# A change to a kernel

A Trainium2 kernel in Tile. Each change is traced through the code before it is run; then its result is given, and at the end why.

## The inputs

The reference program's inputs, by name, type and shape:

~~~text
x: float32 [1, 4096, 512]
ctx_1024: float32 [1, 3202, 512]
itok_BxS2_4_31999: int32 [1, 3202]
ctxb_2048x64: float32 [1, 3202, 64]
L0_xattn_A: float32 [64, 64]
L0_xattn_Bmat: float32 [512, 64]
L0_xattn_Cmat: float32 [64, 512]
L0_xattn_W_in: float32 [512, 512]
L0_xattn_b_in: float32 [512]
L0_xattn_W_qkv: float32 [1536, 512]
L0_xattn_b_qkv: float32 [1536]
L0_xattn_W_o: float32 [512, 512]
L0_xattn_b_o: float32 [512]
L0_xattn_W_prog: float32 [512, 64]
L0_xattn_b_prog: float32 [512]
L0_xattn_g1: float32 [512]
L0_xattn_beta1: float32 [512]
L0_xattn_g2: float32 [512]
L0_xattn_beta2: float32 [512]
~~~

## The kernel

This version passes the check below. Parts that the changes do not touch are left out, as marked.

~~~python
from contextlib import ExitStack
import concourse.bass as bass
import concourse.tile as tile
from concourse import mybir
from concourse.masks import make_identity
from concourse._compat import with_exitstack
F32 = mybir.dt.float32
BF16 = mybir.dt.bfloat16
I32 = mybir.dt.int32
AF = mybir.ActivationFunctionType
ALU = mybir.AluOpType
AX = mybir.AxisListType
PSUM = bass.MemoryType.PSUM
DRAM = bass.MemoryType.DRAM
T, S2, H, NH, HD, NS = 4096, 3202, 512, 8, 64, 64
P = 128
NC = H // P
NCH = 26
CK = 124
NDC = NCH // 2
GC = 4
QB = 512
NQB = T // QB
NT = QB // P
QU = QB // 2
LAG = 3
EPS = 1e-5
L = 16
WARM = 8
NCK = T // L // 2
TOL = 2.0**-21
def keys(c):
    return CK if c < GC else CK - 1
def key0(c):
    return c * (CK - 1) + min(c, GC)
@with_exitstack
def xattn_ssm_kernel(
    ctx: ExitStack,
    tc: tile.TileContext,
    x: bass.AP,
    ctx_in: bass.AP,
    ctxb: bass.AP,
    at: bass.AP,
    bmat: bass.AP,
    cmat: bass.AP,
    w_in: bass.AP,
    b_in: bass.AP,
    wqkv_t: bass.AP,
    b_qkv: bass.AP,
    wo_t: bass.AP,
    b_o: bass.AP,
    wprog_t: bass.AP,
    b_prog: bass.AP,
    g1: bass.AP,
    beta1: bass.AP,
    g2: bass.AP,
    beta2: bass.AP,
    out: bass.AP,
):
    nc = tc.nc
    dram = ctx.enter_context(tc.tile_pool(name="dram", bufs=1, space=DRAM))
    x1d = dram.tile([T, H], F32, name="x1d")
    kd = dram.tile([NC, NDC, P, 2 * CK], F32, name="kd")
    vd = dram.tile([NC, NDC, CK, 2, P], F32, name="vd")
    const = ctx.enter_context(tc.tile_pool(name="const", bufs=1))
    u = const.tile([P, L, NCK], F32, name="u")
    ident = const.tile([P, P], F32, name="ident")
    make_identity(nc, ident)
    ones = const.tile([P, HD], F32, name="ones")
    nc.vector.memset(ones, 1.0)
    neg_half = const.tile([P, 1], F32, name="neg_half")
    nc.gpsimd.memset(neg_half, -0.5)
    g1s = const.tile([P, NC], F32, name="g1s")
    be1s = const.tile([P, NC], F32, name="be1s")
# ... lines 75 to 82 stand in the diff
    modb = const.tile([P, H], F32, name="modb")
    a_t = const.tile([P, P], F32, name="a_t")
    nc.vector.memset(a_t, 0.0)
    actx = ctx.enter_context(ExitStack())
    kv = actx.enter_context(tc.tile_pool(name="kv", bufs=1))
    wq = kv.tile([P, NC, H], F32, name="wq")
    wo = kv.tile([P, NC, H], F32, name="wo")
    ln = actx.enter_context(tc.tile_pool(name="ln", bufs=2))
    def normalize(xt, n, name, later=False):
        st = ln.tile([P, nc.vector.BN_STATS_DIM], F32, tag="st", name=f"st_{name}")
        nc.vector.bn_stats(st[:n], xt[:n])
        mv = ln.tile([P, nc.vector.BN_AGGR_DIM], F32, tag="mv", name=f"mv_{name}")
        nc.vector.bn_aggr(mv[:n], st[:n])
        ve = ln.tile([P, 1], F32, tag="ve", name=f"ve_{name}")
        nc.gpsimd.tensor_scalar(ve[:n], mv[:n, 1:2], EPS, None, ALU.add)
        rstd = ln.tile([P, 1], F32, tag="rstd", name=f"rstd_{name}")
        nc.gpsimd.tensor_tensor(rstd[:n], ve[:n], neg_half[:n], ALU.pow)
        nmr = ln.tile([P, 1], F32, tag="nmr", name=f"nmr_{name}")
        nc.gpsimd.tensor_scalar(
            nmr[:n], mv[:n, 0:1], rstd[:n], -1.0, ALU.mult, ALU.mult
        )
        def scaled():
            xh = ln.tile([P, H], F32, tag="xh", name=f"xh_{name}")
            nc.scalar.activation(
                xh[:n], xt[:n], AF.Identity, bias=nmr[:n], scale=rstd[:n]
            )
            return xh
        return scaled if later else scaled()
    def transposes(pool, tag, xh, n, name):
        tp = pool.tile([P, NC, P], F32, tag=tag, name=f"tp_{name}")
        for c in range(NC):
            nc.tensor.transpose(
# ... lines 115 to 296 stand in the diff
            xn = xnp.tile([P, NC, QU], F32, tag="xn", name=f"xn_{Q}_{half}")
            xns.append(xn)
            for t in range(NT // 2):
                r = Q * QB + half * QU + t * P
                xt = xp_.tile([P, H], F32, tag="x", name=f"x_{r}", bufs=3)
                nc.sync.dma_start(xt, x[r : r + P, :])
                yield False
                scaled = normalize(xt, P, f"x{r}", later=True)
                yield False
                yield False
                xh = scaled()
                yield False
                tp = transposes(ps_m, "m", xh, P, f"x{r}")
                yield True
                nc.scalar.copy(xn[:, :, t * P : (t + 1) * P], tp)
                yield False
                yield False
        for hp in range(NC):
            pq = ps_m.tile([P, 512], F32, tag="m", name=f"pq_{Q}_{hp}")
            for half in range(2):
                for i in range(NC):
                    nc.tensor.matmul(
                        pq[:, half * QU : (half + 1) * QU],
                        wq[:, i, hp * P : (hp + 1) * P],
                        xns[half][:, i, :],
                        start=(i == 0),
                        stop=(i == NC - 1),
                    )
            yield True
            t = qp.tile([P, QB], F32, tag="q", name=f"q_{Q}_{hp}")
            nc.scalar.activation(
                t, pq, AF.Identity, bias=bias[:, hp : hp + 1], scale=HD**-0.5
# ... lines 329 to 334 stand in the diff
        for b in range(2):
            for a in range(2):
                r = slice(a * HD, (a + 1) * HD)
                nc.tensor.matmul(
                    s[:n, a, b, :],
                    kts[(*w["at"][:2], c)][r, b * n : (b + 1) * n],
                    q[r],
                    start=True,
                    stop=True,
                )
        t = sp_.tile([CK, 2, 2, QU], F32, tag="s", name=f"p_{w['name']}_{c}")
        w["s"][c] = t
        w["ps"] = s
        nc.scalar.copy(t[:n], s[:n])
    def running(w, c):
        n, s = keys(2 * c), w["ps"]
        if c == 0:
            w["top"] = w["s"][0]
            return
        before = w["top"]
        if c == 1:
            w["top"] = accp.tile([CK, 2, 2, QU], F32, tag="top", name=f"top_{w['name']}")
        nc.vector.tensor_tensor(w["top"][:n], s[:n], before[:n], ALU.max)
    def maximum(w):
        m = small.tile([P, 2, 2], F32, tag="m", name=f"m_{w['name']}")
        tps = []
        for t in range(2):
            tp = ps_m.tile([P, 2, 2, CK], F32, tag="m", name=f"tt_{w['name']}_{t}")
            tps.append(tp)
            for a in range(2):
                for b in range(2):
                    nc.tensor.transpose(
                        tp[:, a, b, :],
                        w["top"][:, a, b, t * P : (t + 1) * P],
                        ident[:CK, :CK],
                    )
        yield
        for t in range(2):
            nc.vector.tensor_reduce(
                m[:, t, :], tps[t].rearrange("p a b k -> p a (b k)"), AX.X, ALU.max
            )
        yield
        mb = ps_b.tile([P, 2, QU], F32, tag="b", name=f"mb_{w['name']}")
        w["mb"] = mb
        for t in range(2):
            for a in range(2):
                nc.tensor.transpose(
                    mb[:CK, a, t * P : (t + 1) * P],
                    m[:, t, a : a + 1].to_broadcast([P, CK]),
                    ident,
                )
    def subtract(w, c):
        n, t = keys(2 * c), w["s"][c]
        nc.vector.tensor_tensor(
            t[:n],
            t[:n],
            w["mb"][:n].unsqueeze(2).to_broadcast([n, 2, 2, QU]),
            ALU.subtract,
        )
    def weights(w, c):
        n, t = keys(2 * c), w["s"][c]
        nc.scalar.activation(t[:n], t[:n], AF.Exp)
        if w["last"] and c in PE_SUMS:
            return
        before = w.get("acc")
        if before is None:
            w["acc"] = t
            return
        if c == 1:
            w["acc"] = accp.tile([CK, 2, 2, QU], F32, tag="acc", name=f"acc_{w['name']}")
        nc.gpsimd.tensor_tensor(w["acc"][:n], t[:n], before[:n], ALU.add)
    def product(w, c):
        n, t = keys(2 * c), w["s"].pop(c)
        if c == 0:
            w["po"] = ps_o.tile([P, 2, QU], F32, tag="o", name=f"po_{w['name']}")
        for b in range(2):
            for a in range(2):
                nc.tensor.matmul(
                    w["po"][a * HD : (a + 1) * HD, 0, :],
                    vts[(*w["at"][:2], c)][:n, b, a * HD : (a + 1) * HD],
                    t[:n, a, b, :],
                    start=(c == 0 and b == 0),
                    stop=(c == NDC - 1 and b == 1),
                )
        if w["last"] and c in PE_SUMS:
            if c == PE_SUMS[0]:
                w["pd"] = ps_m.tile([P, 512], F32, tag="m", name=f"pd_{w['name']}")
            sums(w["pd"], t, n, c == PE_SUMS[0], False)
    def sums(pd, t, n, start, stop):
        for b in range(2):
            for a in range(2):
                nc.tensor.matmul(
                    pd[a * HD : (a + 1) * HD, :QU],
                    ones[:n],
# ... lines 429 to 432 left out
    def finish_last(w):
        Q, hp, half = w["at"]
        o = o_t[Q, hp][:, half * QU : (half + 1) * QU]
        nc.scalar.copy(o, w["po"][:, 0, :])
        sums(w["pd"], w["acc"], CK, False, True)
        rd = op.tile([P, QU], F32, tag="rd", name="rd_last", bufs=1)
# ... lines 439 to 442 left out
        nc.vector.tensor_tensor(o, o, rd, ALU.mult)
    def finish(w):
        Q, hp, half = w["at"]
        name = w["name"]
        if half == 0:
            o_t[Q, hp] = op.tile([P, QB], F32, tag="o", name=f"o_{Q}_{hp}")
        o = o_t[Q, hp][:, half * QU : (half + 1) * QU]
        nc.scalar.copy(o, w["po"][:, 0, :])
        acc = w["acc"]
        both = accp.tile([CK, 2, QU], F32, tag="both", name=f"both_{name}", bufs=1)
        nc.gpsimd.tensor_tensor(both, acc[:, :, 0, :], acc[:, :, 1, :], ALU.add)
        yield False
        yield False
        pd = ps_m.tile([P, 2, 2, CK], F32, tag="m", name=f"pd_{name}")
        for t in range(2):
            for a in range(2):
                nc.tensor.transpose(
                    pd[:, t, a, :], both[:, a, t * P : (t + 1) * P], ident[:CK, :CK]
                )
        yield True
        rd = small.tile([P, 2, 2], F32, tag="rd", name=f"rd_{name}")
        nc.vector.tensor_reduce(rd, pd, AX.X, ALU.add)
        nc.vector.reciprocal(rd, rd)
        wide = op.tile([P, 2, 2, HD], F32, tag="rd", name=f"wide_{name}", bufs=1)
        nc.scalar.copy(wide, rd.unsqueeze(3).to_broadcast([P, 2, 2, HD]))
        yield False
        yield False
        rb = ps_m.tile([P, 512], F32, tag="m", name=f"rb_{name}")
        for t in range(2):
            nc.tensor.transpose(
                rb[:, t * P : (t + 1) * P],
                wide[:, t].rearrange("p a d -> p (a d)"),
                ident,
            )
        yield True
        nc.vector.tensor_tensor(o, o, rb[:, :QU], ALU.mult)
        yield False
    def project(Q, tiles=range(NT), pools=None):
        xp, n_x, n_t = pools or (xp_, 3, 1)
        for t in tiles:
            r = Q * QB + t * P
            xt = xp.tile([P, H], F32, tag="x", name=f"xr_{r}", bufs=n_x)
            nc.sync.dma_start(xt, x[r : r + P, :])
            yield False
            nc.gpsimd.tensor_tensor(xt, xt, rowb, ALU.add)
            pa = ps_m.tile([P, H], F32, tag="m", name=f"pa_{r}")
            for c in range(NC):
                nc.tensor.matmul(
                    pa,
                    o_t[Q, c][:, t * P : (t + 1) * P],
                    wo[:, c, :],
                    start=(c == 0),
                    stop=(c == NC - 1),
                )
            yield True
            x1 = xp.tile([P, H], F32, tag="x1", name=f"x1_{r}")
            nc.vector.tensor_tensor(x1, pa, xt, ALU.add)
            scaled = normalize(x1, P, f"y{r}", later=True)
            xs = x1
            if Q == NQB - 1:
                nc.gpsimd.tensor_tensor(xt, x1, modb, ALU.add)
                xs = xt
            yield False
            yield False
            yield False
            xh = scaled()
            yield False
            nc.sync.dma_start(x1d[r : r + P, :], xs)
            tp = transposes(ps_m, "m", xh, P, f"y{r}")
            yield True
            xn = xp.tile([P, NC, P], F32, tag="xn2", name=f"xn2_{r}", bufs=n_t)
            nc.scalar.copy(xn, tp)
            yield False
            yield False
            half, c0 = divmod(r // L, NCK)
            hs = slice(half * NS, (half + 1) * NS)
            pu = ps_m.tile([P, P], F32, tag="m", name=f"pu_{r}")
            for c in range(NC):
                nc.tensor.matmul(
                    pu[hs], wc[:, c, :], xn[:, c, :], start=(c == 0), stop=(c == NC - 1)
                )
            yield True
            nc.vector.tensor_scalar(
                u[hs, :, c0 : c0 + P // L].rearrange("s j c -> s c j"),
                pu[hs].rearrange("s (c j) -> s c j", j=L),
                bu[hs],
                None,
                ALU.add,
            )
            yield False
    kts, vts = {}, {}
    def load_k(i, c):
        Q, hp, half = units[i]
        if half == 0:
            t = kp.tile([P, 2 * CK], F32, tag="k", name=f"k_{Q}_{hp}_{c}")
            n = 2 * keys(2 * c)
            nc.sync.dma_start(t[:, :n], kd[hp, c, :, :n])
            kts[Q, hp, c] = t
    def load_v(i, c):
        Q, hp, half = units[i]
        if half == 0:
            t = kp.tile([CK, 2, P], F32, tag="v", name=f"v_{Q}_{hp}_{c}")
            n = keys(2 * c)
            nc.sync.dma_start(t[:n], vd[hp, c, :n])
            vts[Q, hp, c] = t
    units = [(Q, hp, half) for Q in range(NQB) for hp in range(NC) for half in range(2)]
    steps = [(i, c) for i in range(len(units)) for c in range(NDC)]
    AHEAD = 4
    PE_SUMS = range(2, NDC, 2)
    ws, first, rest = {}, [], []
    held = {}
    def at(k):
        if 0 <= k < len(steps):
            return ws[steps[k][0]], steps[k][1]
    def background(more=True):
        for k, g in enumerate((first, rest)):
            for again in range(2):
                if not g or not (more or held.get(k)):
                    break
                was = held.get(k)
                held[k] = next(g[0], None)
                if held[k] is None:
                    g.pop(0)
# ... lines 566 to 573 stand in the diff
        for g in range(len(steps) + NDC + LAG + 2):
            b = g - NDC - LAG
            if g + AHEAD < len(steps):
                load_k(*steps[g + AHEAD])
            if 0 <= b + AHEAD < len(steps):
                load_v(*steps[b + AHEAD])
            if g < len(steps):
                i, c = steps[g]
                Q, hp, half = units[i]
                if c == 0:
                    ws[i] = dict(
                        name=f"{Q}_{hp}_{half}", at=units[i], s={}, last=i == len(units) - 1,
                        q=qt[Q, hp][:, half * QU : (half + 1) * QU],
                    )
                    if (hp, half) == (1, 1) and Q + 1 < NQB:
                        rest.append(queries(Q + 1))
            now, prev, sub, exp, mul = at(g), at(g - 1), at(b), at(b - 1), at(b - 2)
            ends = {k: at(g - k)[0] for k in (1, 2, 3) if at(g - k) and at(g - k)[1] == NDC - 1}
            if 3 in ends and sub:
                subtract(*sub)
            if prev:
                running(*prev)
            if exp:
                weights(*exp)
            if now:
                scores(*now)
            if 3 not in ends and sub:
                subtract(*sub)
            if 2 in ends:
                next(ends[2]["max"])
            if mul:
                product(*mul)
                if mul[0]["last"] and mul[1] == NDC - 1:
                    finish_last(mul[0])
                elif mul[1] == NDC - 1:
                    first.append(finish(mul[0]))
                    if mul[0]["at"][1:] == (NC - 1, 1):
                        rest.insert(0, project(mul[0]["at"][0]))
            if 3 in ends:
                next(ends[3]["max"], None)
            background(more=1 not in ends)
            if 1 in ends:
                ends[1]["max"] = maximum(ends[1])
                next(ends[1]["max"])
        while first or rest:
            background()
    lctx.close()
    tp_ = ctx.enter_context(tc.tile_pool(name="tp_", bufs=1))
    x1r = x1d.rearrange("(v c j) o -> v j c o", v=2, j=L)
    outr = out.rearrange("(v c j) o -> v j c o", v=2, j=L)
    done = (NQB - 1) * QB // L - NCK
    rows = {}
    def fetch(v, j, c0, c1, name):
        if (v, j) not in rows or c0 == 0:
            rows[v, j] = tp_.tile([P, H], F32, tag="row", name=f"row_{name}_{v}_{j}", bufs=2 * L)
        t = rows[v, j][c0:c1]
        nc.sync.dma_start(t, x1r[v, j, c0:c1])
        if c0 == 0:
            nc.gpsimd.tensor_tensor(t, t, modb[:c1], ALU.add)
    tails = [project(NQB - 1, (t,), (tp_, NT, NT)) for t in range(NT)]
    for g in tails:
        next(g)
    for j in range(L):
        fetch(0, j, 0, NCK, "c")
        fetch(1, j, 0, done, "c")
    while tails:
        for g in list(tails):
            if next(g, None) is None:
                tails.remove(g)
    for j in range(L):
        fetch(1, j, done, NCK, "c")
    sp = tp_
    c2 = sp.tile([P, H], F32, name="c2")
    for k in (0, NS):
        nc.scalar.dma_start(c2[k : k + NS], cmat)
    a_half = sp.tile([P, P], F32, name="a_half")
    nc.vector.tensor_scalar(a_half, a_t, 0.5, None, ALU.mult)
    thp = ctx.enter_context(tc.tile_pool(name="thp", bufs=2))
    ps_z = ctx.enter_context(tc.tile_pool(name="ps_z", bufs=3, space=PSUM))
    ps_y = ctx.enter_context(tc.tile_pool(name="ps_y", bufs=3, space=PSUM))
# ... lines 654 to 656 left out
    nc.vector.tensor_copy(us[NS:, 0:1], u[:NS, L - 1, NCK - 1 :])
# ... lines 658 to 660 left out
    def move(dst, t):
        nc.vector.tensor_copy(dst[:, 1:], t[:, : NCK - 1])
        nc.vector.tensor_copy(dst[NS:, 0:1], t[:NS, NCK - 1 :])
    def sweep(first, start, name, each=None):
        banks = {}
        for j in range(first, L):
            q = j // 4
            if q not in banks:
                z = ps_z.tile([P, 4, NCK], F32, tag="z", name=f"z_{name}_{q}")
                if q:
                    nc.tensor.matmul(
                        z, a_t, u[:, 4 * q - 1 : 4 * q + 3, :], start=True, stop=True
                    )
                else:
                    nc.tensor.matmul(z[:, 0, :], a_t, us, start=True, stop=True)
                    nc.tensor.matmul(
                        z[:, 1:, :], a_t, u[:, :3, :], start=False, stop=True,
# ... lines 678 to 681 left out
            before = h[:, j - 1, :] if j > first else start
# ... lines 683 to 686 left out
            th = thp.tile([P, NCK], F32, tag="th", name=f"th_{name}_{j}")
            nc.scalar.activation(th, zj, AF.Tanh, scale=0.5)
            nc.vector.scalar_tensor_tensor(h[:, j, :], th, 1.0, zj, ALU.add, ALU.mult)
            if each is not None:
                each(j)
    def output(j, name):
        s = thp.tile([P, NCK], F32, tag="st", name=f"st_{name}_{j}")
        nc.vector.scalar_tensor_tensor(s, h[:, j, :], 0.5, u[:, j, :], ALU.mult, ALU.add)
        pys = []
        for v in range(2):
            r = slice(v * NS, (v + 1) * NS)
            py = ps_y.tile([P, H], F32, tag="y", name=f"py_{name}_{j}_{v}")
            pys.append(py)
            nc.tensor.matmul(py, s[r], c2[r], start=True, stop=True)
        for v, py in enumerate(pys):
            y = rows[v, j]
            nc.vector.tensor_tensor(y, py, y, ALU.add)
# ... lines 704 to 712 left out
    nc.vector.tensor_reduce(
        top, h[:, L - 1, :], AX.X, ALU.max, apply_absolute_value=True
    )
    nc.vector.tensor_scalar(top, top, TOL, None, ALU.mult)
# ... lines 717 to 720 left out
    nc.vector.tensor_scalar(df, df, -1.0, None, ALU.mult)
    nc.vector.tensor_scalar(df, df, top, None, ALU.is_le)
    nc.vector.tensor_tensor(ok, ok, df, ALU.mult)
    bad = sp.tile([P, 1], F32, name="bad")
    nc.vector.tensor_reduce(bad, ok, AX.X, ALU.add, negate=True)
    nc.vector.tensor_scalar(bad, bad, float(NCK), None, ALU.add)
    pbad = ps_y.tile([P, H], F32, tag="y", name="pbad")
    nc.tensor.matmul(pbad[0:1, 0:1], bad, ones[:, 0:1], start=True, stop=True)
# ... lines 729 to 743 left out
_INS = [
# ... lines 745 to 751 left out
    (_L + "b_in", _columns),
    (_L + "W_qkv", lambda a: a.T),
    (_L + "b_qkv", _columns),
    (_L + "W_o", lambda a: a.T),
    (_L + "b_o", None),
    (_L + "W_prog", lambda a: a.T),
    (_L + "b_prog", lambda a: a.reshape(1, -1)),
    (_L + "g1", _columns),
    (_L + "beta1", _columns),
    (_L + "g2", _columns),
    (_L + "beta2", _columns),
]
def kernel(**inputs):
# ... lines 765 to 767 left out
    from concourse import mybir as _mybir
    from concourse.bass_utils import run_bass_kernel_spmd as _run
    nc = _bacc.Bacc("TRN2", target_bir_lowering=False, num_devices=1)
    arrays, args = {}, []
    for name, lay in _INS:
# ... lines 773 to 775 left out
        args.append(
            nc.dram_tensor(
                f"in_{name}_dram", a.shape, _mybir.dt.from_np(a.dtype), kind="ExternalInput"
            ).ap()
        )
    args.append(nc.dram_tensor("out_dram", (T, H), F32, kind="ExternalOutput").ap())
# ... lines 782 to 784 left out
    return r.results[0]["out_dram"].reshape(1, T, H)
~~~

## The check

Each version is built for the chip and then run in the instruction-level simulator with its race detector on. The run must end, and the outputs must be finite and agree with the reference within bounds. A version can fail by a data race, a semaphore race, a deadlock, NaN or inf, wrong values, a read of memory that it has not written, or a refusal by the build. The simulator fills memory that was never written with NaN and refuses most reads of bytes that still belong to an earlier tile. Tile gives a tile its slot at its first write; tiles of one tag take their slots in the order in which the code first writes them, while other ready work may be reordered; a deadlock over slots is found when the kernel is built.

## Change 1, to the kernel above

~~~diff
--- before.py
+++ after.py
@@ -75,8 +75,6 @@
     g2s = const.tile([P, NC], F32, name="g2s")
     be2s = const.tile([P, NC], F32, name="be2s")
     bqkv = const.tile([P, 3 * NC], F32, name="bqkv")
-    for t, src in ((g1s, g1), (be1s, beta1), (g2s, g2), (be2s, beta2), (bqkv, b_qkv)):
-        nc.sync.dma_start(t, src)
     wc = const.tile([P, NC, NS], F32, name="wc")
     bu = const.tile([P, 1], F32, name="bu")
     rowb = const.tile([P, H], F32, name="rowb")
@@ -115,182 +113,11 @@
                 tp[:, c, :n], xh[:n, c * P : (c + 1) * P], ident[:n, :n]
             )
         return tp[:, :, :n]
-    prep = ExitStack()
-    kps = prep.enter_context(tc.tile_pool(name="kps", bufs=2, space=PSUM))
-    wp = prep.enter_context(tc.tile_pool(name="wkv", bufs=1))
-    cin = prep.enter_context(tc.tile_pool(name="cin", bufs=3))
-    ctp = prep.enter_context(tc.tile_pool(name="cT", bufs=2))
-    wk = wp.tile([P, NC, H], F32, name="wk")
-    wv = wp.tile([P, NC, H], F32, name="wv")
-    wsrc = wqkv_t.rearrange("(c p) o -> p c o", p=P)
-    nc.scalar.dma_start(wk, wsrc[:, :, H : 2 * H])
-    nc.scalar.dma_start(wv, wsrc[:, :, 2 * H : 3 * H])
-    nc.scalar.dma_start(wq, wsrc[:, :, 0:H])
-    nc.scalar.dma_start(wo, wo_t.rearrange("(c p) o -> p c o", p=P))
-    bias = const.tile([P, 3 * NC], F32, name="bias")
-    for k, w in ((1, wk), (2, wv), (0, wq)):
-        pb = kps.tile([P, 512], F32, tag="t", name=f"pb_{k}")
-        for o in range(NC):
-            for i in range(NC):
-                nc.tensor.matmul(
-                    pb[:, o : o + 1],
-                    w[:, i, o * P : (o + 1) * P],
-                    be1s[:, i : i + 1],
-                    start=(i == 0),
-                    stop=(i == NC - 1),
-                )
-        nc.vector.tensor_tensor(
-            bias[:, k * NC : (k + 1) * NC],
-            pb[:, :NC],
-            bqkv[:, k * NC : (k + 1) * NC],
-            ALU.add,
-        )
-        for i in range(NC):
-            nc.vector.tensor_scalar(
-                w[:, i, :], w[:, i, :], g1s[:, i : i + 1], None, ALU.mult
-            )
-    nc.vector.tensor_scalar(bias[:, :NC], bias[:, :NC], HD**-0.5, None, ALU.mult)
-    for g in range(0, NCH, GC):
-        chunks = range(g, min(g + GC, NCH))
-        k0 = key0(g)
-        n_g = sum(keys(c) for c in chunks)
-        ct = ctp.tile([P, NC, GC * CK], F32, tag="ct", name=f"ct_{g}")
-        for c in chunks:
-            n, o = keys(c), key0(c) - k0
-            xt = cin.tile([CK, H], F32, tag="cx", name=f"cx_{c}")
-            nc.sync.dma_start(xt[:n], ctx_in[key0(c) : key0(c) + n, :])
-            xh = normalize(xt, n, f"c{c}")
-            copy = nc.vector.tensor_copy if c % 2 else nc.scalar.copy
-            copy(ct[:, :, o : o + n], transposes(kps, "t", xh, n, f"c{c}"))
-            pv = kps.tile([P, 512], F32, tag="v", name=f"pv_{c}")
-            for i in range(NC):
-                nc.tensor.matmul(
-                    pv[:n, :H],
-                    ct[:, i, o : o + n],
-                    wv[:, i, :],
-                    start=(i == 0),
-                    stop=(i == NC - 1),
-                )
-            vs = cin.tile([CK, NC, P], F32, tag="vs", name=f"vs_{c}")
-            nc.scalar.copy(vs[:n], pv[:n, :H])
-            nc.sync.dma_start(
-                vd[:, c // 2, :n, c % 2, :].rearrange("h p d -> p h d"), vs[:n]
-            )
-        for hp in range(NC):
-            pk = kps.tile([P, 512], F32, tag="k", name=f"pk_{g}_{hp}", bufs=3)
-            for i in range(NC):
-                nc.tensor.matmul(
-                    pk[:, :n_g],
-                    wk[:, i, hp * P : (hp + 1) * P],
-                    ct[:, i, :n_g],
-                    start=(i == 0),
-                    stop=(i == NC - 1),
-                )
-            ks = cin.tile([P, GC * CK], F32, tag="ks", name=f"ks_{g}_{hp}")
-            nc.scalar.activation(
-                ks[:, :n_g], pk[:, :n_g], AF.Identity, bias=bias[:, NC + hp : NC + hp + 1]
-            )
-            for c in chunks[::2]:
-                n, o = 2 * keys(c), key0(c) - k0
-                nc.sync.dma_start(kd[hp, c // 2, :, :n], ks[:, o : o + n])
-    prep.close()
-    ps_m = actx.enter_context(tc.tile_pool(name="ps_m", bufs=2, space=PSUM))
-    lctx = ExitStack()
-    ps_s = lctx.enter_context(tc.tile_pool(name="ps_s", bufs=2, space=PSUM))
-    ps_b = lctx.enter_context(tc.tile_pool(name="ps_b", bufs=1, space=PSUM))
-    ps_o = lctx.enter_context(tc.tile_pool(name="ps_o", bufs=1, space=PSUM))
-    with tc.tile_pool(name="prep", bufs=1) as pp:
-        for k in (0, NS):
-            nc.scalar.dma_start(a_t[k : k + NS, k : k + NS], at)
-        win = pp.tile([P, NC, H], F32, name="win")
-        nc.scalar.dma_start(win, w_in.rearrange("(c p) i -> p c i", p=P))
-        bm = pp.tile([P, NC, NS], F32, name="bm")
-        nc.scalar.dma_start(bm, bmat.rearrange("(c p) s -> p c s", p=P))
-        bi = pp.tile([P, NC], F32, name="bi")
-        nc.scalar.dma_start(bi, b_in)
-        pb = ps_o.tile([P, 512], F32, tag="o", name="pb")
-        for c in range(NC):
-            nc.tensor.matmul(
-                pb[:NS, 0:1], bm[:, c, :], bi[:, c : c + 1], start=(c == 0), stop=False
-            )
-        for i in range(NC):
-            pw = ps_m.tile([P, 512], F32, tag="m", name=f"pw_{i}")
-            for c in range(NC):
-                nc.tensor.matmul(
-                    pw[:, :NS],
-                    win[:, c, i * P : (i + 1) * P],
-                    bm[:, c, :],
-                    start=(c == 0),
-                    stop=(c == NC - 1),
-                )
-            nc.vector.tensor_copy(wc[:, i, :], pw[:, :NS])
-        for i in range(NC):
-            nc.tensor.matmul(
-                pb[:NS, 0:1], wc[:, i, :], be2s[:, i : i + 1], start=False, stop=(i == NC - 1)
-            )
-        for k in (0, NS):
-            nc.vector.tensor_copy(bu[k : k + NS], pb[:NS, 0:1])
-        for i in range(NC):
-            nc.vector.tensor_scalar(
-                wc[:, i, :], wc[:, i, :], g2s[:, i : i + 1], None, ALU.mult
-            )
-        cb = pp.tile([CK, NCH, NS], F32, name="cb")
-        a = GC * CK
-        nc.scalar.dma_start(
-            cb[:, :GC, :], ctxb[:a, :].rearrange("(c p) d -> p c d", p=CK)
-        )
-        nc.scalar.dma_start(
-            cb[: CK - 1, GC:, :], ctxb[a:, :].rearrange("(c p) d -> p c d", p=CK - 1)
-        )
-        wp_t = pp.tile([NS, H], F32, name="wp_t")
-        nc.scalar.dma_start(wp_t, wprog_t)
-        bp = pp.tile([1, 2, H], F32, name="bp")
-        nc.scalar.dma_start(bp[:, 0, :], b_prog)
-        nc.scalar.dma_start(bp[:, 1, :], b_o.rearrange("(a h) -> a h", a=1))
-        pm = ps_m.tile([P, 512], F32, tag="m", name="pm")
-        for c in range(NCH):
-            n = keys(c)
-            nc.tensor.matmul(
-                pm[:NS, 0:1],
-                cb[:n, c, :],
-                ones[:n, 0:1],
-                start=(c == 0),
-                stop=(c == NCH - 1),
-            )
-        mean = pp.tile([NS, 1], F32, name="mean")
-        nc.vector.tensor_scalar(mean, pm[:NS, 0:1], 1.0 / S2, None, ALU.mult)
-        ones_row = pp.tile([1, P], F32, name="ones_row")
-        nc.vector.memset(ones_row, 1.0)
-        def rows(dst, k, name, terms):
-            pr = ps_m.tile([P, 512], F32, tag="m", name=f"pr_{name}")
-            for i, (left, right) in enumerate(terms):
-                nc.tensor.matmul(
-                    pr[0:1, :], left, right, start=(i == 0), stop=(i == len(terms) - 1)
-                )
-            row = pp.tile([1, H], F32, name=f"row_{name}")
-            nc.vector.tensor_tensor(row, pr[0:1, :], bp[:, k, :], ALU.add)
-            pmod = ps_m.tile([P, 512], F32, tag="m", name=f"pmod_{name}")
-            nc.tensor.matmul(pmod, ones_row, row, start=True, stop=True)
-            nc.vector.tensor_copy(dst, pmod)
-        rows(modb, 0, "mod", [(mean, wp_t)])
-        rows(
-            rowb,
-            1,
-            "o",
-            [
-                (bias[:, 2 * NC + c : 2 * NC + c + 1], wo[:, c, :])
-                for c in range(NC)
-            ],
-        )
     xp_ = actx.enter_context(tc.tile_pool(name="xp", bufs=2))
     xnp = actx.enter_context(tc.tile_pool(name="xnp", bufs=2))
     qp = actx.enter_context(tc.tile_pool(name="qp", bufs=6))
-    accp = actx.enter_context(tc.tile_pool(name="accp", bufs=2))
-    op = actx.enter_context(tc.tile_pool(name="op", bufs=6))
-    small = actx.enter_context(tc.tile_pool(name="small", bufs=2))
-    kp = lctx.enter_context(tc.tile_pool(name="kp", bufs=NDC))
-    sp_ = lctx.enter_context(tc.tile_pool(name="sp_", bufs=NDC + LAG + 4))
-    qt, o_t = {}, {}
+    ps_m = actx.enter_context(tc.tile_pool(name="ps_m", bufs=2, space=PSUM))
+    qt = {}
     def queries(Q):
         xns = []
         for half in range(2):
@@ -329,6 +156,243 @@
             )
             qt[Q, hp] = t
             yield False
+    prep = ExitStack()
+    kps = prep.enter_context(tc.tile_pool(name="kps", bufs=2, space=PSUM))
+    wp = prep.enter_context(tc.tile_pool(name="wkv", bufs=1))
+    cin = prep.enter_context(tc.tile_pool(name="cin", bufs=3))
+    ctp = prep.enter_context(tc.tile_pool(name="cT", bufs=2))
+    wsrc = wqkv_t.rearrange("(c p) o -> p c o", p=P)
+    bias = const.tile([P, 3 * NC], F32, name="bias")
+    wk = wp.tile([P, NC, H], F32, name="wk")
+    wv = wp.tile([P, NC, H], F32, name="wv")
+    raw = [wp.tile([P, NC, H], F32, name=f"w{k}") for k in "qkv"]
+    def fetch_w(k):
+        nc.scalar.dma_start(raw[k], wsrc[:, :, k * H : (k + 1) * H])
+    def gain(k, w):
+        for i in range(NC):
+            nc.vector.tensor_scalar(
+                w[:, i, :], raw[k][:, i, :], g1s[:, i : i + 1], None, ALU.mult
+            )
+    def shift(k):
+        pr = ps_m.tile([P, 512], F32, tag="m", name=f"pr_{k}")
+        for i in range(NC):
+            nc.tensor.matmul(
+                pr[0:1, :], be1s[:, i : i + 1], raw[k][:, i, :],
+                start=(i == 0), stop=(i == NC - 1),
+            )
+        yield
+        row = wp.tile([1, H], F32, name=f"shift_{k}")
+        nc.vector.tensor_copy(row, pr[0:1, :])
+        yield
+        pb = ps_m.tile([P, 512], F32, tag="m", name=f"pb_{k}")
+        for o in range(NC):
+            nc.tensor.matmul(
+                pb[:, o : o + 1], row[:, o * P : (o + 1) * P], ones[0:1, 0:1],
+                start=True, stop=True,
+            )
+        yield
+        nc.vector.tensor_tensor(
+            bias[:, k * NC : (k + 1) * NC],
+            pb[:, :NC],
+            bqkv[:, k * NC : (k + 1) * NC],
+            ALU.add,
+        )
+        yield
+    def side():
+        fetch_w(0)
+        yield from shift(2)
+        nc.scalar.dma_start(wo, wo_t.rearrange("(c p) o -> p c o", p=P))
+        yield
+        gain(0, wq)
+        yield from shift(0)
+        nc.vector.tensor_scalar(bias[:, :NC], bias[:, :NC], HD**-0.5, None, ALU.mult)
+        win = wp.tile([P, NC, H], F32, name="win")
+        nc.scalar.dma_start(win, w_in.rearrange("(c p) i -> p c i", p=P))
+        bm = wp.tile([P, NC, NS], F32, name="bm")
+        nc.scalar.dma_start(bm, bmat.rearrange("(c p) s -> p c s", p=P))
+        bi = wp.tile([P, NC], F32, name="bi")
+        nc.scalar.dma_start(bi, b_in)
+        cb = wp.tile([CK, NCH, NS], F32, name="cb")
+        a = GC * CK
+        nc.scalar.dma_start(
+            cb[:, :GC, :], ctxb[:a, :].rearrange("(c p) d -> p c d", p=CK)
+        )
+        nc.scalar.dma_start(
+            cb[: CK - 1, GC:, :], ctxb[a:, :].rearrange("(c p) d -> p c d", p=CK - 1)
+        )
+        for _ in range(6):
+            yield
+        nc.scalar.dma_start(rowb, b_o.rearrange("(a h) -> a h", a=1).to_broadcast([P, H]))
+        nc.scalar.dma_start(modb, b_prog.to_broadcast([P, H]))
+        wp_t = wp.tile([NS, H], F32, name="wp_t")
+        nc.scalar.dma_start(wp_t, wprog_t)
+        for k in (0, NS):
+            nc.scalar.dma_start(a_t[k : k + NS, k : k + NS], at)
+        pw = ps_m.tile([P, 512], F32, tag="m", name="pw")
+        for c in range(NC):
+            nc.tensor.matmul(
+                pw[:NS, :], bm[:, c, :], win[:, c, :], start=(c == 0), stop=(c == NC - 1)
+            )
+        yield
+        wct = wp.tile([NS, H], F32, name="wct")
+        nc.vector.tensor_copy(wct, pw[:NS, :])
+        yield
+        pt = ps_m.tile([P, NC, P], F32, tag="m", name="pt")
+        for i in range(NC):
+            nc.tensor.transpose(
+                pt[:, i, :NS], wct[:, i * P : (i + 1) * P], ident[:NS, :NS]
+            )
+        yield
+        wcr = wp.tile([P, NC, NS], F32, name="wcr")
+        nc.vector.tensor_copy(wcr, pt[:, :, :NS])
+        for i in range(NC):
+            nc.vector.tensor_scalar(
+                wc[:, i, :], wcr[:, i, :], g2s[:, i : i + 1], None, ALU.mult
+            )
+        yield
+        pb = ps_m.tile([P, 512], F32, tag="m", name="pb")
+        for c in range(NC):
+            nc.tensor.matmul(
+                pb[:NS, 0:1], bm[:, c, :], bi[:, c : c + 1], start=(c == 0), stop=False
+            )
+        for i in range(NC):
+            nc.tensor.matmul(
+                pb[:NS, 0:1], wcr[:, i, :], be2s[:, i : i + 1], start=False, stop=(i == NC - 1)
+            )
+        yield
+        for k in (0, NS):
+            nc.vector.tensor_copy(bu[k : k + NS], pb[:NS, 0:1])
+        sums = wp.tile([CK, 2, NS], F32, name="sums")
+        nc.vector.tensor_reduce(
+            sums[:, 0, :], cb[:, :GC, :].rearrange("p c d -> p d c"), AX.X, ALU.add
+        )
+        nc.vector.tensor_reduce(
+            sums[: CK - 1, 1, :],
+            cb[: CK - 1, GC:, :].rearrange("p c d -> p d c"),
+            AX.X,
+            ALU.add,
+        )
+        yield
+        pm = ps_m.tile([P, 512], F32, tag="m", name="pm")
+        for i, n in enumerate((CK, CK - 1)):
+            nc.tensor.matmul(
+                pm[:NS, 0:1], sums[:n, i, :], ones[:n, 0:1], start=(i == 0), stop=(i == 1)
+            )
+        yield
+        mean = wp.tile([NS, 1], F32, name="mean")
+        nc.vector.tensor_scalar(mean, pm[:NS, 0:1], 1.0 / S2, None, ALU.mult)
+        yield
+        for dst, terms in (
+            (modb, [(mean, wp_t)]),
+            (rowb, [(bias[:, 2 * NC + c : 2 * NC + c + 1], wo[:, c, :]) for c in range(NC)]),
+        ):
+            pr = ps_m.tile([P, 512], F32, tag="m", name="pr")
+            for i, (left, right) in enumerate(terms):
+                nc.tensor.matmul(
+                    pr, left.to_broadcast([left.shape[0], P]), right,
+                    start=(i == 0), stop=(i == len(terms) - 1),
+                )
+            yield
+            nc.vector.tensor_tensor(dst, pr, dst, ALU.add)
+            yield
+        yield from queries(0)
+    cxs, xhs, cts = {}, {}, {}
+    def load_chunk(c):
+        if c < NCH:
+            n = keys(c)
+            xt = cin.tile([CK, H], F32, tag="cx", name=f"cx_{c}", bufs=5)
+            nc.sync.dma_start(xt[:n], ctx_in[key0(c) : key0(c) + n, :])
+            cxs[c] = xt
+    def norm_chunk(c):
+        if c < NCH:
+            xhs[c] = normalize(cxs.pop(c), keys(c), f"c{c}")
+    def turn_chunk(c):
+        if c < NCH:
+            g, n = c // GC, keys(c)
+            if c % GC == 0:
+                cts[g] = ctp.tile([P, NC, GC * CK], F32, tag="ct", name=f"ct_{g}")
+            o = key0(c) - key0(g * GC)
+            copy = nc.vector.tensor_copy if c % 2 else nc.scalar.copy
+            copy(cts[g][:, :, o : o + n], transposes(kps, "t", xhs.pop(c), n, f"c{c}"))
+    with tc.manual_schedule():
+        load_chunk(0)
+        nc.scalar.dma_start(g1s, g1)
+        fetch_w(2)
+        load_chunk(1)
+        for t, src in ((be1s, beta1), (bqkv, b_qkv), (g2s, g2), (be2s, beta2)):
+            nc.sync.dma_start(t, src)
+        load_chunk(2)
+        fetch_w(1)
+        load_chunk(3)
+        norm_chunk(0)
+        norm_chunk(1)
+        turn_chunk(0)
+        gain(2, wv)
+        turn_chunk(1)
+        norm_chunk(2)
+        work = side()
+        first = shift(1)
+        for c in range(NCH):
+            load_chunk(c + 4)
+            norm_chunk(c + 3)
+            g, n = c // GC, keys(c)
+            ct, o = cts[g], key0(c) - key0(g * GC)
+            pv = kps.tile([P, 512], F32, tag="v", name=f"pv_{c}")
+            for i in range(NC):
+                nc.tensor.matmul(
+                    pv[:n, :H],
+                    ct[:, i, o : o + n],
+                    wv[:, i, :],
+                    start=(i == 0),
+                    stop=(i == NC - 1),
+                )
+            turn_chunk(c + 2)
+            vs = cin.tile([CK, NC, P], F32, tag="vs", name=f"vs_{c}")
+            nc.scalar.copy(vs[:n], pv[:n, :H])
+            nc.sync.dma_start(
+                vd[:, c // 2, :n, c % 2, :].rearrange("h p d -> p h d"), vs[:n]
+            )
+            if c < GC:
+                if c == 0:
+                    gain(1, wk)
+                next(first)
+            else:
+                next(work, None)
+            if c % GC < GC - 1 and c < NCH - 1:
+                continue
+            n_g = o + n
+            for hp in range(NC):
+                pk = kps.tile([P, 512], F32, tag="k", name=f"pk_{g}_{hp}")
+                for i in range(NC):
+                    nc.tensor.matmul(
+                        pk[:, :n_g],
+                        wk[:, i, hp * P : (hp + 1) * P],
+                        ct[:, i, :n_g],
+                        start=(i == 0),
+                        stop=(i == NC - 1),
+                    )
+                ks = cin.tile([P, GC * CK], F32, tag="ks", name=f"ks_{g}_{hp}")
+                nc.scalar.activation(
+                    ks[:, :n_g], pk[:, :n_g], AF.Identity, bias=bias[:, NC + hp : NC + hp + 1]
+                )
+                for b in range(g * GC, c + 1, 2):
+                    m, k = 2 * keys(b), key0(b) - key0(g * GC)
+                    nc.sync.dma_start(kd[hp, b // 2, :, :m], ks[:, k : k + m])
+                for _ in range(2 if g > 2 else 1):
+                    next(work, None)
+        left = sum(1 for _ in work)
+        assert left < 12, left
+    prep.close()
+    lctx = ExitStack()
+    ps_s = lctx.enter_context(tc.tile_pool(name="ps_s", bufs=2, space=PSUM))
+    ps_b = lctx.enter_context(tc.tile_pool(name="ps_b", bufs=1, space=PSUM))
+    ps_o = lctx.enter_context(tc.tile_pool(name="ps_o", bufs=1, space=PSUM))
+    accp = actx.enter_context(tc.tile_pool(name="accp", bufs=2))
+    op = actx.enter_context(tc.tile_pool(name="op", bufs=6))
+    small = actx.enter_context(tc.tile_pool(name="small", bufs=2))
+    kp = lctx.enter_context(tc.tile_pool(name="kp", bufs=NDC))
+    sp_ = lctx.enter_context(tc.tile_pool(name="sp_", bufs=NDC + LAG + 4))
+    o_t = {}
     def scores(w, c):
         n, q = keys(2 * c), w["q"]
         s = ps_s.tile([P, 2, 2, QU], F32, tag="s", name=f"s_{w['name']}_{c}")
@@ -566,8 +630,6 @@
                     continue
                 if not was:
                     break
-    for _ in queries(0):
-        pass
     with tc.manual_schedule():
         for g in range(AHEAD):
             load_k(*steps[g])
~~~

### Trace

1. Hunks in order, without judgement.
- Hunk 1 removes the five sync loads of g1s, be1s, g2s, be2s and bqkv.
- Hunk 2 removes the old prep and opens xp_, xnp, qp and ps_m (tag "m", 2 banks) early.
- Hunk 3 adds a new prep. It has pools kps, wp (bufs=1), cin and ctp; the list `raw`; generators `shift` and `side`; chunk helpers; and one `tc.manual_schedule()` block. The later pools open after `prep.close()`.
- Hunk 4 removes the eager `queries(0)` loop, now at the end of `side`.

2. Removed loads. Does each constant still get a writer before its first reader? `nc.scalar.dma_start(g1s, g1)` precedes `gain(2, wv)`. The loop over be1s, bqkv, g2s and be2s precedes `first` and `work`. bias columns 4..7 are written in `shift(1)`, columns 8..11 in `shift(2)` and columns 0..3 in `shift(0)`. All five constants have writers in time.

3. Does bias for K exist before pk_0_0 reads it? `shift(1)` yields four times: after pr, row, pb and the add. `next(first)` runs at c=0, 1, 2 and 3. The fourth call emits the add, and only then does the c=3 iteration reach the hp loop. Closed by the placement of `next(first)` above `n_g = o + n`.

4. PSUM. During prep, kps holds t, v and k at 2 banks each, which is 6, and ps_m adds 2, giving 8. After `prep.close()`, a ps_s tile is 2*2*256*4 = 4096 bytes, two banks, times 2 = 4. ps_b, ps_o and ps_m add 1+1+2, giving 8 again. The accumulation groups in pb columns run one after another, and each `start=True, stop=True` in `shift` stands alone, so a later clear of the bits does not spoil finished data.

5. SBUF in prep, roughly. Const is about 15 KiB, wq and wo 16, ln about 5, xp_ 12, xnp 8, qp 12, wp about 68, cin about 22 and ctp 15.5. That is near 174 KiB, well under the roughly 208 KiB usable.

6. Tile identity in wp. The lines are:
`wk = wp.tile([P, NC, H], F32, name="wk")`
`wv = wp.tile([P, NC, H], F32, name="wv")`
`raw = [wp.tile([P, NC, H], F32, name=f"w{k}") for k in "qkv"]`
The list makes tiles named wq, wk and wv. Two of these names are already taken in this very pool, where bufs=1, and no tag is given. Tiles of one tag share the slots. Do the scaled weights and the raw weights share one?

7. Two readings of the default tag apply. If it follows the name, raw[2] and wv share the single slot "wv", and raw[1] and wk share "wk". If it follows the assigned variable, the three list elements have at most one variable, `raw`, so they may share a single slot among themselves. Each reading needs to be run.

8. Reading by name. `fetch_w(2)` is the first write of raw[2] and takes slot "wv". Then `gain(2, wv)` executes `nc.vector.tensor_scalar(w[:, i, :], raw[k][:, i, :], ...)` at i=0. This is wv's first write, so it needs the slot. The slot is free only after every accessor of raw[2]. Those include the reads by this instruction and by i=1..3, and the matmuls of `shift(2)` in `side`, which first runs in the c=3 hp loop. The instruction needs raw[2] as input and needs raw[2] gone to get its output slot, so no order satisfies both. `gain(1, wk)` at c=0 repeats the pattern with raw[1].

9. Reading by variable. raw[2] takes the one slot, and `fetch_w(1)` needs it next. The last reader of raw[2] is the `shift(2)` matmul, emitted from c=3 on. Before it come `gain(1, wk)` and `shift(1)`, which need raw[1]. In a manual schedule the code order stands, so this reading also ends in a circular wait. Only a default that keeps equal names apart, and list elements too, escapes.

10. Are the other slots sound if that escape holds? Take ln's tag "xh" with bufs=2, shared by `norm_chunk` and `queries(0)`. `side` yields 4+1+4+6+8+4 = 27 times before `queries`. The `next(work)` calls number 4 at c=3, reach 12 after c=7, 20 after c=11 and 32 after c=15 (g=3 calls twice per hp). They reach 44 after c=19.

11. In `queries(0)`, each tile yields seven times. The x load is call 28, the xh write 31 and the transposes 32, all inside the c=15 hp loop. For the second tile the xh write is 38 and the transposes 39, inside c=19's. For the third, the load is 42, the xh write is 45 and the transposes 46. Call 45 is the single one at c=20 and call 46 the single one at c=21.

12. At c=20 `norm_chunk(23)` has written xh_c23, and call 45 writes the query xh. Both slots are then live. At c=21 `norm_chunk(24)` asks for an xh slot before `turn_chunk(23)` and before call 46, the only releasers. Walked in code order, no slot is free. On the engines alone this need not hang: the PE transposes for chunk 23 depend only on earlier copies, so ScalarE could wait for them. Whether the builder lets a release traced later free the slot is not printed, and the Trainium skill does not say. This is a second, weaker suspicion of the same kind.

13. Does `assert left < 12, left` trip? `queries(0)` yields 28 + 8 = 36 times, so `side` totals 63. The calls available are 22 single ones plus 3*4 + 4*8 = 44, which is 66. left is 0, and the assertion holds.

14. ct with bufs=2: ct_2 is first written by `turn_chunk(8)` at c=6, and the pk reads of ct_0 were emitted at c=3. cx with bufs=5: `load_chunk(c + 4)` reuses the slot of chunk c-1, normalized long before. Neither blocks.

15. New operands. The stride-0 stationary `left.to_broadcast(...)` resembles `m[:, t, a : a + 1].to_broadcast` already fed to the array, and it steps one row in dim 0. `tensor_reduce` reads rearranged SBUF along free dims only. PSUM is read by at most one input in `nc.vector.tensor_tensor(dst, pr, dst, ALU.add)`. wp_t and mean span 64 partitions each. No illegal operand appears.

16. Weighing. The repeated names in a one-slot pool come first, at `gain(2, wv)`, and are certain on every schedule under either default tag: the write needs the slot of the tile it reads. The build would find this as a slot deadlock. The xh ordering at c=21 points to the same class. A refusal over duplicate names is a smaller alternative, and a pass requires both default-tag readings to be wrong. The forecast is a deadlock found at build.

Verdict before the run: it deadlocks (chance of passing: 7 in 100).

### Result

The version deadlocked.

~~~text
DeadlockException: Deadlock detected!
Tile wv_118 (needed by I-170, InstTensorScalarPtr from kernel.py::173) is waiting for a slot of tag 'wv' (without tag= or offset=, a tile's tag is its name) of pool 'wkv' (bufs=1); all of that tag's slots are held by wv_121.
If the tiles on a line above must be live at the same time, raise bufs= for their tag or give some of them another tag.
  line 844, in kernel: with _tile.TileContext(nc) as tc:
~~~

## Trying a fix

Steps 6 and 8 found it: `wv_118`, wanted by I-170 at line 173, waits in pool `wkv` (bufs=1) for the `wv` slot that `wv_121`, the raw copy, holds. Distinct names cure it for `wk` too; reading and writing one tile would spoil `shift`.

~~~diff
--- before.py
+++ after.py
@@ -166,5 +166,5 @@
     wk = wp.tile([P, NC, H], F32, name="wk")
     wv = wp.tile([P, NC, H], F32, name="wv")
-    raw = [wp.tile([P, NC, H], F32, name=f"w{k}") for k in "qkv"]
+    raw = [wp.tile([P, NC, H], F32, name=f"raw_{k}") for k in "qkv"]
     def fetch_w(k):
         nc.scalar.dma_start(raw[k], wsrc[:, :, k * H : (k + 1) * H])
~~~

The five weight tiles of `wkv` now have five names, so each `gain` reads one slot and writes another. Two more slots of 8 KiB are taken than before; the 68 KiB in step 5 already counts them. What remains is the `xh` order at c=21 in step 12: if the builder frees slots strictly in code order, that deadlock now shows. PE can turn chunk 23 without the waiting ScalarE write, so a pass is likelier. Chance of passing: 72 in 100.

The patched version passed the check.

The run confirms that the rename cures the fault; no run on a chip was made. No order is added, and raw and scaled weights keep their overlap. It costs two more slots, 16 KiB per partition, which fit. The `xh` order at c=21, untouched by the patch, did not stop the build either. The same line mends both `wk` and `wv`, and the code shows no third clash in `wkv`.

## Why change 1 failed

The rule that decides is in the message: without `tag=` or `offset=`, a tile's tag is its name. With bufs=1, an instruction may not take as input the last tile of a tag and make the first write of another tile of that tag.

Before the change each weight was loaded and scaled in place, as one tile under one name, so `wk` and `wv` asked for no second slot. `raw[0]` had no such clash after it either: its target `wq` lies in pool `kv`.

On a chip. The build stops while the instructions are being ordered, so no program exists and nothing reaches a chip.

The trace in hindsight. The verdict was right, and step 8 decided it. The message settles step 7's doubt in favour of the name, so step 9's reading by variable falls away.

Step 16 is false in "certain on every schedule under either default tag: the write needs the slot of the tile it reads". By variable, `wv` and `raw` are different tags, and the first wait would be at `fetch_w(1)`, as step 9 has it.

Step 12's suspicion about `xh` rests on calls 45 and 46, which recount correctly. The patched version keeps that order with bufs=2 and passes, so it is no deadlock under this builder. The run does not show how the builder frees the slot.

To carry over. When a change adds tiles without `tag=` to a pool, list the evaluated names, f-strings in loops included, against those already in that pool. With bufs=1, two equal names whose tiles must be live together, such as the input and output of one instruction, deadlock the build.
